# A change to a kernel

A Trainium2 kernel in Tile for eight cores. Each change is traced through the code before it is run; then its result is given, and at the end why.

## The inputs

From the reference program:

~~~python
kernel_name = 'mk_recurrent_d2_jaxref_r8_0e0e1d'
~~~

The reference program's inputs, by name, type and shape, before any split over the cores:

~~~text
L0_attn_x: bfloat16 [4, 1024, 128]
L0_attn_Wk: bfloat16 [128, 128]
L0_attn_Wq: bfloat16 [128, 128]
L0_attn_Wv: bfloat16 [128, 128]
L0_attn_Wa: bfloat16 [128, 128]
L0_attn_Wb: bfloat16 [128, 128]
L0_ffn_w1_w: bfloat16 [512, 128]
L0_ffn_w1_s: bfloat16 [512]
L0_ffn_w2_w: bfloat16 [512, 128]
L0_ffn_w2_s: bfloat16 [512]
L0_ffn_h1_w: bfloat16 [512, 512]
L0_ffn_h1_s: bfloat16 [512]
L0_ffn_h2_w: bfloat16 [512, 512]
L0_ffn_h2_s: bfloat16 [512]
L0_ffn_w3_w: bfloat16 [128, 512]
L0_ffn_w3_s: bfloat16 [128]
L1_attn_Wq: bfloat16 [128, 512]
L1_attn_bq: bfloat16 [512]
L1_attn_Wk: bfloat16 [128, 512]
L1_attn_bk: bfloat16 [512]
L1_attn_Wv: bfloat16 [128, 512]
L1_attn_bv: bfloat16 [512]
L1_attn_Wo: bfloat16 [512, 128]
L1_attn_bo: bfloat16 [128]
L1_attn_alpha: bfloat16 [8, 64]
L1_attn_aug_param: bfloat16 [1, 8, 64]
L1_attn_ln_scale: bfloat16 [128]
L1_attn_ln_bias: bfloat16 [128]
L1_ffn_W_qkv: bfloat16 [128, 384]
L1_ffn_b_qkv: bfloat16 [384]
L1_ffn_W_gate: bfloat16 [128, 8]
L1_ffn_b_gate: bfloat16 [8]
L1_ffn_W_experts: bfloat16 [8, 128, 128]
L1_ffn_b_experts: bfloat16 [8, 128]
~~~

## The kernel

This version passes the check below.

~~~python
from contextlib import ExitStack
import concourse.tile as tile
import concourse.bass as bass
from concourse import mybir
from concourse.libnrt import PhysicalAddress, get_dma_mask_from_physical, logical_to_physical_core_id
from concourse.kernels.custom_comms.operand import DstId, remote_transfer
AF = mybir.ActivationFunctionType
ALU = mybir.AluOpType
AX = mybir.AxisListType
ENG = mybir.EngineType
F32 = mybir.dt.float32
BF = mybir.dt.bfloat16
I32 = mybir.dt.int32
U32 = mybir.dt.uint32
UNSAFE = 4096.0 * 8.0
def input_shard_spec():
    return {"L0_attn_x": (("core_a", "core_b"), "hbm", None)}
def kernel(tc, ins, outs):
    nc = tc.nc
    V, S, G, T = nc.vector, nc.scalar, nc.gpsimd, nc.tensor
    out = outs[0].rearrange("b s d -> (b s) d").rearrange("(r p) d -> p r d", p=128)
    x = ins["L0_attn_x"]
    def bc(ap, shape):
        return ap.to_broadcast(shape)
    with tc.sbuf_pool(name="cst", bufs=1) as cp, tc.sbuf_pool(name="wrk", bufs=2) as wp, \
            ExitStack() as l0x, tc.psum_pool(name="ps", bufs=3) as ps, \
            tc.psum_pool(name="pm", bufs=2) as pmp:
        def sb(name, shape, dt=BF):
            return cp.tile(shape, dt, name=name)
        l0p = l0x.enter_context(tc.sbuf_pool(name="l0", bufs=1))
        def sb0(name, shape, dt=BF):
            return l0p.tile(shape, dt, name=name)
        def psS():
            return ps.tile([128, 2, 512], F32, name="psS", tag="S")
        def psm(shape=(128, 512), dt=F32):
            return pmp.tile(list(shape), dt, name="psm", tag="m")
        xin = sb("xin", [128, 4, 128])
        nc.sync.dma_start(out=xin[:], in_=x[0].rearrange("(t p) d -> p t d", t=4))
        wz = sb("wz", [128, 512])
        V.memset(wz[:], 0.0)
        eps0 = sb("eps0", [128, 1], F32)
        V.memset(eps0[:], 1e-5)
        junk = sb("junk", [128, 4], F32)
        def load(eng, name, shape, src, dt=BF, mk=sb):
            t = mk("w_" + name, shape, dt)
            eng.dma_start(out=t[:], in_=src)
            return t
        r4 = "(p c) i -> p c i"
        w1n = load(S, "w1", [128, 4, 128], ins["L0_ffn_w1_w"].rearrange(r4, c=4), mk=sb0)
        w2n = load(S, "w2", [128, 4, 128], ins["L0_ffn_w2_w"].rearrange(r4, c=4), mk=sb0)
        S.activation(junk[:, 0:1], eps0[:], AF.Sqrt)
        wq0 = load(nc.sync, "wq0", [128, 128], ins["L0_attn_Wq"][:, :], mk=sb0)
        wa0 = load(nc.sync, "wa0", [128, 128], ins["L0_attn_Wa"][:, :], mk=sb0)
        wk0 = load(nc.sync, "wk0", [128, 128], ins["L0_attn_Wk"][:, :], mk=sb0)
        h1n = load(nc.sync, "h1", [128, 4, 512], ins["L0_ffn_h1_w"].rearrange(r4, c=4), mk=sb0)
        scb = sb("scb", [128, 5, 4])
        for k, nm in enumerate(["w1_s", "w2_s"]):
            nc.sync.dma_start(out=scb[:, k, :], in_=ins["L0_ffn_" + nm].rearrange("(p c) -> p c", c=4))
        wb0 = load(nc.sync, "wb0", [128, 128], ins["L0_attn_Wb"][:, :], mk=sb0)
        wv0 = load(nc.sync, "wv0", [128, 128], ins["L0_attn_Wv"][:, :], mk=sb0)
        for k, nm in ((2, "h1_s"), (3, "h2_s")):
            nc.sync.dma_start(out=scb[:, k, :], in_=ins["L0_ffn_" + nm].rearrange("(p c) -> p c", c=4))
        h2n = load(nc.sync, "h2", [128, 4, 512], ins["L0_ffn_h2_w"].rearrange(r4, c=4), mk=sb0)
        w3n = load(nc.sync, "w3", [128, 512], ins["L0_ffn_w3_w"][:, :], mk=sb0)
        nc.sync.dma_start(out=scb[:, 4, 0:1], in_=ins["L0_ffn_w3_s"].rearrange("(p c) -> p c", c=1))
        wqkv = load(nc.sync, "wqkv", [128, 384], ins["L1_ffn_W_qkv"][:, :])
        rows = sb("rows", [1, 1024])
        R_BQKV, R_BG, R_LS, R_LB, R_BO = 0, 384, 512, 640, 768
        for off, src in [(R_BQKV, ins["L1_ffn_b_qkv"]), (R_BG, ins["L1_ffn_b_gate"]), (R_LS, ins["L1_attn_ln_scale"]),
                         (R_LB, ins["L1_attn_ln_bias"]), (R_BO, ins["L1_attn_bo"])]:
            n = src.shape[0]
            nc.sync.dma_start(out=rows[0:1, off:off + n], in_=src[None, :])
        pcb = sb("pcb", [128, 5, 4])
        for k, src in enumerate([ins["L1_attn_bq"], ins["L1_attn_bk"], ins["L1_attn_bv"]]):
            nc.sync.dma_start(out=pcb[:, k, :], in_=src.rearrange("(p c) -> p c", c=4))
        nc.sync.dma_start(out=pcb[:, 3, :], in_=ins["L1_attn_alpha"].rearrange("h d -> (h d)").rearrange("(p c) -> p c", c=4))
        nc.sync.dma_start(out=pcb[:, 4, :], in_=ins["L1_attn_aug_param"].rearrange("o h d -> (o h d)").rearrange("(p c) -> p c", c=4))
        wq1 = load(nc.sync, "wq1", [128, 512], ins["L1_attn_Wq"][:, :])
        wk1 = load(nc.sync, "wk1", [128, 512], ins["L1_attn_Wk"][:, :])
        wv1 = load(nc.sync, "wv1", [128, 512], ins["L1_attn_Wv"][:, :])
        wg = load(nc.sync, "wg", [128, 8], ins["L1_ffn_W_gate"][:, :])
        we = load(nc.sync, "we", [128, 8, 128], ins["L1_ffn_W_experts"].rearrange("e d f -> d e f"))
        wo = load(nc.sync, "wo", [128, 4, 128], ins["L1_attn_Wo"].rearrange(r4, c=4))
        bexp = load(nc.sync, "bexp", [8, 128], ins["L1_ffn_b_experts"][:, :])
        ident = sb("ident", [128, 128])
        G.memset(ident[:], 1.0)
        G.affine_select(out=ident[:], in_=ident[:], compare_op=ALU.is_equal, fill=0.0, base=0, pattern=[[-1, 128]], channel_multiplier=1)
        ones = sb("ones", [128, 128])
        G.memset(ones[:], 1.0)
        u = sb0("u", [128, 8, 129])
        G.memset(u[:, :, 128:129], 1.0)
        mhalf = sb("mhalf", [128, 4], F32)
        G.memset(mhalf[:], -0.5)
        zer4 = sb("zer4", [128, 4], F32)
        G.memset(zer4[:], 0.0)
        wpad = sb("wpad", [128, 2, 16, 32])
        G.memset(wpad[:].bitcast(F32), 0.0)
        brow = sb("brow", [1, 2, 16, 32])
        G.memset(brow[:].bitcast(F32), 0.0)
        vpad = sb("vpad", [128, 8, 16, 32])
        G.memset(vpad[:].bitcast(F32), 0.0)
        G.memset(vpad[:, :, :, 8:9], 1.0)
        ind = sb("ind", [128, 8])
        G.memset(ind[:], 0.125)
        G.affine_select(out=ind[:], in_=ind[:], compare_op=ALU.is_ge, fill=0.0, base=0, pattern=[[-16, 8]], channel_multiplier=1)
        G.affine_select(out=ind[:], in_=ind[:], compare_op=ALU.is_ge, fill=0.0, base=15, pattern=[[16, 8]], channel_multiplier=-1)
        indT = sb("indT", [8, 128])
        G.memset(indT[:], 1.0)
        G.affine_select(out=indT[:], in_=indT[:], compare_op=ALU.is_ge, fill=0.0, base=0, pattern=[[1, 128]], channel_multiplier=-16)
        G.affine_select(out=indT[:], in_=indT[:], compare_op=ALU.is_ge, fill=0.0, base=15, pattern=[[-1, 128]], channel_multiplier=16)
        sel = sb("sel", [8, 8, 128])
        G.memset(sel[:], 1.0)
        G.affine_select(out=sel[:], in_=sel[:], compare_op=ALU.is_equal, fill=0.0, base=0, pattern=[[-1, 8], [0, 128]], channel_multiplier=1)
        iota = sb("iota", [128, 4, 8], F32)
        G.iota(iota[:], pattern=[[0, 4], [1, 8]], base=0, channel_multiplier=0, allow_small_or_imprecise_dtypes=True)
        peerN = sb("peerN", [128, 512])
        peerT = sb("peerT", [128, 512])
        sin = sb("sin", [128, 4], F32)
        gath = sb("gath", [128, 4, 8, 4, 32])
        def evac(eng, dst, src):
            if eng is V:
                V.tensor_copy(dst, src)
            else:
                S.copy(dst, src)
        def transp(dst, blocks, eng):
            pt = psm((128, len(blocks), 128), BF)
            for k, b in enumerate(blocks):
                T.transpose(pt[:, k, :], b, ident[:])
            evac(eng, dst, pt[:])
        with tc.collective(replica_groups=[list(range(8))], shared_outs=[peerN[:], peerT[:], sin[:], gath[:]], sems=7) as cc:
            sem_n, sem_x, sem_s = cc.sems[0:3]
            sem_g = cc.sems[3:7]
            def arms(engines=(ENG.Pool,), n=128):
                for arm in tc.SwitchCoreId(list(engines), n=n):
                    r = arm.logical % 8
                    base = arm.logical % 128 - r
                    odd = arm.node_id_4 & 1 if n == 512 else 0
                    def to(k, arm=arm, base=base, odd=odd):
                        ph = logical_to_physical_core_id(base + k, odd, trn_type="TRN2")
                        pa = PhysicalAddress.from_phys(ph)
                        return [DstId(rid=arm.pa.rid, pnc=pa.pnc)], get_dma_mask_from_physical(arm.pa.phys % 128, ph)
                    yield r, to
            def swap(src, dst, sem):
                for r, to in arms():
                    d, m = to(r ^ 1)
                    cc.remote_dma_fused([remote_transfer(dst_ids=d, dma_engine_mask=m, remote_sem=sem.sem, src=src(r), dst=dst[:])])
                cc.wait_inc(sem, 16, acquire=[dst[:]])
            warm = psS()
            for k in range(8):
                T.matmul(warm[:, k % 2, :], wz[:, 0:128], wz[:], start=True, stop=True)
            def ln_stats(src, st, mv):
                for t in range(4):
                    V.bn_stats(st[:, t, :], src(t))
                    V.bn_aggr(mv[:, t, :], st[:, t, :])
            def ln_apply(src, dst, mv, rs, nmr):
                S.activation(rs[:], mv[:, :, 1], AF.Sqrt, bias=eps0[:])
                V.reciprocal(rs[:], rs[:])
                V.scalar_tensor_tensor(nmr[:], mv[:, :, 0], -1.0, rs[:], ALU.mult, ALU.mult)
                for t in range(4):
                    if t < 2:
                        V.tensor_scalar(dst(t), src(t), mv[:, t, 0:1], rs[:, t:t + 1], ALU.subtract, ALU.mult)
                    else:
                        S.activation(dst(t), src(t), AF.Identity, bias=nmr[:, t:t + 1], scale=rs[:, t:t + 1])
            def small(n):
                return sb("st" + n, [128, 4, 6], F32), sb("mv" + n, [128, 4, 2], F32), sb("rs" + n, [128, 4], F32), sb("nmr" + n, [128, 4], F32)
            xn0 = sb0("xn0", [128, 4, 128])
            xnT = sb("xnT", [128, 512])
            st, mv, rs, nmr = small("0")
            ln_stats(lambda t: xin[:, t, :], st, mv)
            ln_apply(lambda t: xin[:, t, :], lambda t: xn0[:, t, :], mv, rs, nmr)
            S.activation(junk[:, 1:2], rs[:, 0:1], AF.Tanh)
            w12T = sb0("w12T", [128, 8, 128])
            transp(w12T[:, 0:4, :], [w1n[:, c, :] for c in range(4)], V)
            transp(w12T[:, 4:8, :], [w2n[:, c, :] for c in range(4)], V)
            transp(xnT[:].rearrange("d (t p) -> d t p", t=4), [xn0[:, t, :] for t in range(4)], V)
            swap(lambda r: xnT[:], peerN, sem_n)
            pm = psm()
            T.matmul(pm[:, 0:128], wa0[:], wq0[:], start=True, stop=True)
            bT = sb0("bT", [128, 128])
            S.copy(bT[:], pm[:, 0:128])
            pm = psm()
            T.matmul(pm[:, 0:128], bT[:], wk0[:], start=True, stop=True)
            amat = sb0("amat", [128, 128])
            S.copy(amat[:], pm[:, 0:128])
            scf = sb("scf", [128, 6, 4], F32)
            V.tensor_copy(scf[:, 0:2, :], scb[:, 0:2, :])
            V.tensor_scalar(scf[:, 0, :], scf[:, 0, :], 0.5, None, ALU.mult)
            V.tensor_tensor(scf[:, 1, :], scf[:, 0, :], scf[:, 1, :], ALU.mult)
            h0 = sb0("h0", [128, 4, 512])
            def ffn1(c):
                pa = psS()
                T.matmul(pa[:, 0, :], w12T[:, c, :], xnT[:], start=True, stop=True)
                T.matmul(pa[:, 1, :], w12T[:, 4 + c, :], xnT[:], start=True, stop=True)
                sa = wp.tile([128, 512], F32, name="sa", tag="sa")
                S.activation(sa[:], pa[:, 0, :], AF.Tanh, scale=scf[:, 0, c:c + 1])
                V.scalar_tensor_tensor(sa[:], sa[:], 1.0, pa[:, 0, :], ALU.add, ALU.mult)
                V.scalar_tensor_tensor(h0[:, c, :], pa[:, 1, :], scf[:, 1, c:c + 1], sa[:], ALU.mult, ALU.mult)
            ffn1(0)
            pm = psm()
            T.matmul(pm[:], amat[:], xnT[:], start=True, stop=True)
            tT = sb0("tT", [128, 512])
            S.copy(tT[:], pm[:])
            ffn1(1)
            def big_T(wn, name, engs):
                wT = sb0(name, [128, 4, 512])
                for c in range(4):
                    transp(wT[:, c, :].rearrange("p (o f) -> p o f", o=4), [wn[:, o, c::4] for o in range(4)], engs[c])
                return wT
            halvesN = (xnT, peerN)
            prs = []
            def scores(t):
                e = psS()
                for j in range(2):
                    T.matmul(e[:, j, :], tT[:, t * 128:(t + 1) * 128], halvesN[j][:], start=True, stop=True)
                ef = e[:].rearrange("p a b -> p (a b)")
                nm = wp.tile([128, 1], F32, name="nm", tag="nm")
                V.tensor_reduce(nm[:], ef, AX.X, ALU.max, negate=True)
                pr = sb0(f"pr{t}", [128, 1024])
                S.activation(pr[:], ef, AF.Exp, bias=nm[:])
                prs.append(pr)
            ffn1(2)
            ffn1(3)
            h1T = big_T(h1n, "h1T", (S, S, S, S))
            for t in range(4):
                scores(t)
            wbT = sb("wbT", [128, 128])
            transp(wbT[:][:, None, :], [wb0[:]], S)
            pm = psm()
            T.matmul(pm[:, 0:128], wv0[:], wbT[:], start=True, stop=True)
            wvb = sb("wvb", [128, 128])
            S.copy(wvb[:], pm[:, 0:128])
            for hh in range(2):
                pm = psm((128, 4, 128))
                for t in range(4):
                    T.matmul(pm[:, t, :], halvesN[hh][:, t * 128:(t + 1) * 128], wvb[:], start=True, stop=True)
                evac(S if hh == 0 else V, u[:, hh * 4:hh * 4 + 4, 0:128], pm[:])
            V.tensor_copy(scf[:, 2:4, :], scb[:, 2:4, :])
            V.tensor_copy(scf[:, 4, 0:1], scb[:, 4, 0:1])
            h2T = big_T(h2n, "h2T", (V, V, V, V))
            w3s = sb0("w3s", [128, 512])
            G.tensor_scalar(w3s[:], w3n[:], scf[:, 4, 0:1], None, ALU.mult)
            w3T = sb0("w3T", [128, 4, 128])
            transp(w3T[:], [w3s[:, c::4] for c in range(4)], V)
            def hidden(src, wT, k, name):
                h = sb0(name, [128, 4, 512])
                for c2 in range(2):
                    pa = psS()
                    for j in range(2):
                        co = 2 * c2 + j
                        for c in range(4):
                            T.matmul(pa[:, j, :], wT[:, c, co * 128:(co + 1) * 128], src[:, c, :], start=(c == 0), stop=(c == 3))
                    for j in range(2):
                        co = 2 * c2 + j
                        S.activation(h[:, co, :], pa[:, j, :], AF.Gelu, scale=scf[:, k, co:co + 1])
                return h
            hA = hidden(h0, h1T, 2, "hA")
            sraw = sb0("sraw", [128, 4, 128], F32)
            def attn_out(t):
                prT = wp.tile([128, 8, 128], BF, name="prT", tag="prT")
                transp(prT[:], [prs[t][:, k * 128:(k + 1) * 128] for k in range(8)], V)
                so = psm((128, 129))
                for k in range(8):
                    T.matmul(so[:], prT[:, k, :], u[:, k, :], start=(k == 0), stop=(k == 7))
                ri = wp.tile([128, 1], F32, name="ri", tag="ri")
                V.reciprocal(ri[:], so[:, 128:129])
                V.tensor_scalar(sraw[:, t, :], so[:, 0:128], ri[:], 0.5, ALU.mult, ALU.mult)
            for t in range(4):
                attn_out(t)
            hB = hidden(hA, h2T, 3, "hB")
            gp = psm((128, 4, 128))
            for t in range(4):
                for c in range(4):
                    T.matmul(gp[:, t, :], hB[:, c, t * 128:(t + 1) * 128], w3T[:, c, :], start=(c == 0), stop=(c == 3))
            gth = sb0("gth", [128, 4, 128], F32)
            S.activation(gth[:], gp[:], AF.Tanh, scale=0.5)
            S.activation(junk[:, 2:3], gth[:, 0, 0:1], AF.Square)
            sg = sb0("sg", [128, 4, 128], F32)
            V.tensor_tensor(sg[:], gp[:], sraw[:], ALU.mult)
            x1 = sb("x1", [128, 4, 128], F32)
            for a_ in range(2):
                sl = slice(2 * a_, 2 * a_ + 2)
                V.scalar_tensor_tensor(x1[:, sl, :], gth[:, sl, :], 1.0, sg[:, sl, :], ALU.add, ALU.mult)
                V.tensor_tensor(x1[:, sl, :], x1[:, sl, :], xin[:, sl, :], ALU.add)
            pcf = sb("pcf", [128, 5, 4], F32)
            G.tensor_copy(pcf[:], pcb[:])
            dec = sb("dec", [128, 4], F32)
            S.activation(dec[:], pcf[:, 3, :], AF.Tanh, scale=0.5)
            omd = sb("omd", [128, 4], F32)
            G.tensor_scalar(omd[:], dec[:], -0.5, 0.5, ALU.mult, ALU.add)
            G.tensor_scalar(dec[:], dec[:], 0.5, 0.5, ALU.mult, ALU.add)
            haug = sb("haug", [128, 4], F32)
            G.tensor_scalar(haug[:], pcf[:, 4, :], 0.5, 0.0, ALU.mult, ALU.add)
            woh = sb("woh", [128, 4, 128])
            G.tensor_scalar(woh[:], wo[:], 0.5, None, ALU.mult)
            wom = sb("wom", [128, 4, 128])
            for c in range(4):
                G.tensor_scalar(wom[:, c, :], wo[:, c, :], omd[:, c:c + 1], None, ALU.mult)
            G.tensor_copy(wpad[:, :, :, 0:8], wqkv[:, 0:256].rearrange("p (s h d) -> p s h d", s=2, d=8))
            G.tensor_copy(brow[:, :, :, 0:8], rows[0:1, 0:256].rearrange("p (s h d) -> p s h d", s=2, d=8))
            G.memset(brow[:, 1, :, 8:9], 1.0)
            wsq = sb("wsq", [128, 256])
            G.tensor_tensor(wsq[:], wqkv[:, 0:256], wqkv[:, 0:256], ALU.mult)
            bsq = sb("bsq", [1, 256], F32)
            G.tensor_tensor(bsq[:], rows[0:1, 0:256], rows[0:1, 0:256], ALU.mult)
            pm = psm()
            for k in range(8):
                T.matmul(pm[:, k:k + 1], brow[0:1].rearrange("p s h d -> p (s h d)")[:, k * 128:(k + 1) * 128], ones[0:1, 0:1], start=True, stop=True)
            bpad = sb("bpad", [128, 8], F32)
            V.tensor_copy(bpad[:], pm[:, 0:8])
            isq8 = 8.0 ** -0.5
            V.tensor_scalar(bpad[:, 0:4], bpad[:, 0:4], isq8, None, ALU.mult)
            pm = psm()
            T.matmul(pm[0:1, 0:256], ones[:, 0:1], wsq[:], start=True, stop=True)
            nrm = sb("nrm", [1, 64], F32)
            V.tensor_reduce(nrm[:, 0:32], pm[0:1, 0:256].rearrange("p (h d) -> p h d", d=8), AX.X, ALU.add)
            V.tensor_reduce(nrm[:, 32:64], bsq[:].rearrange("p (h d) -> p h d", d=8), AX.X, ALU.add)
            V.tensor_scalar(nrm[:, 0:32], nrm[:, 0:32], 162.0, None, ALU.mult)
            V.scalar_tensor_tensor(nrm[:, 0:32], nrm[:, 32:64], 5.1, nrm[:, 0:32], ALU.mult, ALU.add)
            V.tensor_tensor(nrm[:, 0:16], nrm[:, 0:16], nrm[:, 16:32], ALU.mult)
            flag = sb("flag", [1, 1], I32)
            bmx = sb("bmx", [1, 1], F32)
            V.tensor_reduce(bmx[:], nrm[:, 0:16], AX.X, ALU.max)
            V.tensor_scalar(flag[:], bmx[:], UNSAFE, None, ALU.is_gt)
            unsafe = nc.values_load(flag[0:1, 0:1], engines=(ENG.PE, ENG.DVE), min_val=0, max_val=1)
            pm = psm()
            T.matmul(pm[:, 0:256], ones[0:1, 0:128], rows[0:1, R_LS:R_LS + 256], start=True, stop=True)
            lsb = sb("lsb", [128, 256], F32)
            V.tensor_scalar(lsb[:], pm[:, 0:256], 0.5, None, ALU.mult)
            pm = psm()
            for c in range(4):
                T.matmul(pm[0:1, 0:128], ones[:, 0:1], wo[:, c, :], start=(c == 0), stop=(c == 3))
            bo2 = sb("bo2", [1, 128])
            V.scalar_tensor_tensor(bo2[:], pm[0:1, 0:128], 0.5, rows[0:1, R_BO:R_BO + 128], ALU.mult, ALU.add)
            xn1 = sb("xn1", [128, 4, 128])
            st1, mv1, rs1, nmr1 = small("1")
            ln_stats(lambda t: x1[:, t, :], st1, mv1)
            ln_apply(lambda t: x1[:, t, :], lambda t: xn1[:, t, :], mv1, rs1, nmr1)
            pt = psm((128, 512), BF)
            for t in range(4):
                T.transpose(pt[:, t * 128:(t + 1) * 128], xn1[:, t, :], ident[:])
            xT = sb("xT", [128, 512])
            V.tensor_copy(xT[:, 0:256], pt[:, 0:256])
            S.copy(xT[:, 256:512], pt[:, 256:512])
            S.activation(junk[:, 3:4], xT[:, 511:512], AF.Exp)
            swap(lambda r: xT[:], peerT, sem_x)
            qf = [sb(f"qf{g}", [128, 512]) for g in range(4)]
            kf = [sb(f"kf{g}", [128, 1024]) for g in range(4)]
            halves = (xT, peerT)
            def proj_q(g, eng=V):
                pm = psm()
                T.matmul(pm[:], wpad[:, 0, 4 * g:4 * g + 4, :], xT[:], start=True, stop=True)
                if eng is V:
                    V.tensor_scalar(qf[g][:], pm[:], isq8, bpad[:, g:g + 1], ALU.mult, ALU.add)
                else:
                    S.activation(qf[g][:], pm[:], AF.Identity, bias=bpad[:, g:g + 1], scale=isq8)
            def proj_k(g, hh):
                pm = psm()
                T.matmul(pm[:], wpad[:, 1, 4 * g:4 * g + 4, :], halves[hh][:], start=True, stop=True)
                V.tensor_scalar(kf[g][:, hh * 512:(hh + 1) * 512], pm[:], bpad[:, 4 + g:5 + g], None, ALU.add)
            def proj_v(hh):
                pm = psm()
                for t in range(4):
                    T.matmul(pm[:, t * 128:(t + 1) * 128], halves[hh][:, t * 128:(t + 1) * 128], wqkv[:, 256:384], start=True, stop=True)
                V.tensor_copy(vpad[:, hh * 4:hh * 4 + 4, :, 0:8], pm[:].rearrange("p (t h d) -> p t h d", t=4, d=8))
            def guard(g):
                with tc.If(unsafe > 0):
                    if g == 0:
                        proj_k(0, 1)
                    e = psm()
                    for t in range(4):
                        mt = wp.tile([128, 4, 32], BF, name="mt", tag="mt")
                        nm2 = wp.tile([128, 2], F32, name="nm2", tag="nm2")
                        V.memset(mt[:], 0.0)
                        for hh in range(4):
                            for j in range(2):
                                T.matmul(e[:], qf[g][32 * hh:32 * hh + 32, t * 128:(t + 1) * 128],
                                         kf[g][32 * hh:32 * hh + 32, j * 512:(j + 1) * 512], start=True, stop=True,
                                         tile_position=(32 * hh, 0))
                                V.tensor_reduce(nm2[:, j:j + 1], e[:], AX.X, ALU.max, negate=True)
                            V.tensor_tensor(mt[:, hh, 8:9], nm2[:, 0:1], nm2[:, 1:2], ALU.min)
                        T.matmul(e[:, 0:128], mt[:].rearrange("p a b -> p (a b)"), ident[:], start=True, stop=True)
                        V.tensor_tensor(qf[g][:, t * 128:(t + 1) * 128], qf[g][:, t * 128:(t + 1) * 128], e[:, 0:128], ALU.add)
            l0x.close()
            ppool = l0x.enter_context(tc.sbuf_pool(name="pp", bufs=22))
            s1 = sb("s1", [128, 4, 128], F32)
            moe = sb("moe", [128, 4, 128], F32)
            q1 = sb("q1", [128, 4, 512])
            qk = sb("qk", [128, 4, 512])
            th = sb("th", [128, 4, 512])
            vv = sb("vv", [128, 4, 512])
            stt = sb("stt", [128, 4, 512])
            y = sb("y", [128, 4, 512])
            ab = sb("ab", [128, 512])
            xs = [sb(f"xs{e}", [128, 512]) for e in range(8)]
            se = sb("se", [128, 4], F32)
            oT = [sb(f"oT{g}", [128, 512]) for g in range(4)]
            xo = sb("xo", [128, 4, 4, 32])
            def st_q1(c):
                pm = psm()
                T.matmul(pm[:], wq1[:, c::4], xT[:], start=True, stop=True)
                V.tensor_scalar(q1[:, c, :], pm[:], pcf[:, 0, c:c + 1], None, ALU.add)
            def st_qk(c):
                pm = psm()
                T.matmul(pm[:], wk1[:, c::4], xT[:], start=True, stop=True)
                V.scalar_tensor_tensor(qk[:, c, :], pm[:], pcf[:, 1, c:c + 1], q1[:, c, :], ALU.add, ALU.mult)
            def st_th(c):
                S.activation(th[:, c, :], q1[:, c, :], AF.Tanh, scale=haug[:, c:c + 1])
            ex = sb("ex", [128, 8, 8], F32)
            atg = sb("atg", [128, 8, 8])
            gate = sb("gate", [128, 4, 8], F32)
            atcT = sb("atcT", [8, 2, 512])
            atT, cT = atcT[:, 0, :], atcT[:, 1, :]
            def st_sc():
                sc = psm((128, 8, 8))
                for t in range(4):
                    for c in range(4):
                        T.matmul(sc[:, t, :], qk[:, c, t * 128:(t + 1) * 128], ind[:], start=(c == 0), stop=(c == 3))
                for t in range(4):
                    T.matmul(sc[:, 4 + t, :], xT[:, t * 128:(t + 1) * 128], wg[:], start=True, stop=False)
                    T.matmul(sc[:, 4 + t, :], ones[0:1, 0:128], rows[0:1, R_BG:R_BG + 8], start=False, stop=True)
                mx = wp.tile([128, 8], F32, name="mx8", tag="mx8")
                V.tensor_reduce(mx[:], sc[:], AX.X, ALU.max)
                V.tensor_tensor(ex[:], sc[:], bc(mx[:][:, :, None], [128, 8, 8]), ALU.subtract)
            def st_sm():
                S.activation(ex[:], ex[:], AF.Exp)
                mx = wp.tile([128, 8], F32, name="mx8", tag="mx8")
                V.tensor_reduce(mx[:], ex[:], AX.X, ALU.add)
                V.reciprocal(mx[:], mx[:])
                V.tensor_tensor(atg[:, 0:4, :], ex[:, 0:4, :], bc(mx[:, 0:4][:, :, None], [128, 4, 8]), ALU.mult)
                V.tensor_tensor(gate[:], ex[:, 4:8, :], bc(mx[:, 4:8][:, :, None], [128, 4, 8]), ALU.mult)
            def st_T8():
                pt = psm((8, 2, 512), BF)
                for h in range(2):
                    for t in range(4):
                        T.transpose(pt[:, h, t * 128:(t + 1) * 128], atg[:, 4 * h + t, :], ident[:])
                V.tensor_copy(atcT[:], pt[:])
            def st_ab():
                pm = psm()
                T.matmul(pm[:], indT[:], atT, start=True, stop=True)
                V.tensor_copy(ab[:], pm[:])
            def st_vv(c):
                pm = psm()
                T.matmul(pm[:], wv1[:, c::4], xT[:], start=True, stop=True)
                V.scalar_tensor_tensor(vv[:, c, :], pm[:], pcf[:, 2, c:c + 1], ab[:], ALU.add, ALU.mult)
            def st_scan(c):
                V.tensor_tensor_scan(stt[:, c, :], bc(dec[:, c:c + 1], [128, 512]), vv[:, c, :], 0.0, ALU.mult, ALU.add)
                V.tensor_copy(se[:, c:c + 1], stt[:, c, 511:512])
            def st_send():
                swap(lambda r: (zer4 if r % 2 else se)[:], sin, sem_s)
            def st_scan2(c):
                V.tensor_tensor_scan(stt[:, c, :], bc(dec[:, c:c + 1], [128, 512]), vv[:, c, :], sin[:, c:c + 1], ALU.mult, ALU.add)
                G.tensor_tensor(y[:, c, :], stt[:, c, :], q1[:, c, :], ALU.mult)
            def st_top():
                top = sb("top", [128, 4, 8], F32)
                tix = sb("tix", [128, 4, 8], U32)
                for t in range(4):
                    V.max(top[:, t, :], gate[:, t, :])
                    V.max_index(tix[:, t, :], top[:, t, :], gate[:, t, :])
                tif = sb("tif", [128, 4, 2], F32)
                V.tensor_copy(tif[:], tix[:, :, 0:2])
                eq = sb("eq", [128, 2, 4, 8], F32)
                for k in range(2):
                    V.tensor_tensor(eq[:, k], iota[:], bc(tif[:, :, k:k + 1], [128, 4, 8]), ALU.is_equal)
                    G.tensor_tensor(eq[:, k], eq[:, k], bc(top[:, :, k:k + 1], [128, 4, 8]), ALU.mult)
                G.tensor_tensor(atg[:, 4:8, :], eq[:, 0], eq[:, 1], ALU.add)
            def st_xs(e):
                pm = psm()
                T.matmul(pm[:], sel[:, e, :], cT, start=True, stop=True)
                V.tensor_tensor(xs[e][:], pm[:], xT[:], ALU.mult)
            def st_moe():
                pm = psm((128, 4, 128))
                for t in range(4):
                    tsl = slice(t * 128, (t + 1) * 128)
                    T.matmul(pm[:, t, :], cT[:, tsl], bexp[:], start=True, stop=False)
                    T.matmul(pm[:, t, :], ones[0:1, 0:128], rows[0:1, 256:384], start=False, stop=False)
                    for e in range(8):
                        T.matmul(pm[:, t, :], xs[e][:, tsl], we[:, e, :], start=False, stop=(e == 7))
                V.tensor_copy(moe[:], pm[:])
            st2, mv2, rs2, _ = small("2")
            po_box = []
            def st_po():
                po = psm((128, 4, 128))
                for t in range(4):
                    tsl = slice(t * 128, (t + 1) * 128)
                    for c in range(4):
                        T.matmul(po[:, t, :], y[:, c, tsl], wom[:, c, :], start=(c == 0), stop=False)
                        T.matmul(po[:, t, :], th[:, c, tsl], woh[:, c, :], start=False, stop=False)
                    T.matmul(po[:, t, :], ones[0:1, 0:128], bo2[:], start=False, stop=True)
                ln_stats(lambda t: po[:, t, :], st2, mv2)
                V.tensor_scalar(rs2[:], mv2[:, :, 1], 1e-6, None, ALU.add)
                G.tensor_tensor(rs2[:], rs2[:], mhalf[:], ALU.pow)
                po_box.append(po)
            def st_s1():
                for t in range(4):
                    V.tensor_scalar(s1[:, t, :], po_box[0][:, t, :], mv2[:, t, 0:1], rs2[:, t:t + 1], ALU.subtract, ALU.mult)
                G.tensor_tensor(s1[:], s1[:], bc(lsb[:, 0:128][:, None, :], [128, 4, 128]), ALU.mult)
                G.tensor_tensor(s1[:], s1[:], bc(lsb[:, 128:256][:, None, :], [128, 4, 128]), ALU.add)
            fs = [sb(f"f{g}", [128, 4, 4, 8], F32) for g in range(4)]
            tgs = [sb(f"tg{g}", [128, 4, 32], F32) for g in range(4)]
            def fin_a(g):
                dsl = slice(32 * g, 32 * g + 32)
                pt = psm((128, 4, 4, 32), BF)
                for t in range(4):
                    T.transpose(pt[:, t].rearrange("p a b -> p (a b)"), oT[g][:, t * 128:(t + 1) * 128], ident[:])
                ri = wp.tile([128, 4, 4], F32, name="ri16", tag="ri16")
                V.reciprocal(ri[:], pt[:, :, :, 8])
                V.tensor_tensor(fs[g][:], pt[:, :, :, 0:8], bc(ri[:][:, :, :, None], [128, 4, 4, 8]), ALU.mult)
                ff = fs[g][:].rearrange("p t a b -> p t (a b)")
                V.tensor_tensor(ff, ff, moe[:, :, dsl], ALU.add)
            def fin_b(g):
                dsl = slice(32 * g, 32 * g + 32)
                ff = fs[g][:].rearrange("p t a b -> p t (a b)")
                S.activation(tgs[g][:], ff, AF.Tanh, scale=0.5)
                V.tensor_tensor(ff, ff, s1[:, :, dsl], ALU.mult)
                V.scalar_tensor_tensor(tgs[g][:], tgs[g][:], 1.0, ff, ALU.add, ALU.mult)
                V.tensor_tensor(xo[:, g], tgs[g][:], x1[:, :, dsl], ALU.add)
                for r, to in arms((ENG.Pool, ENG.SP), n=512):
                    d, m = to(0)
                    cc.remote_dma_fused([remote_transfer(dst_ids=d, dma_engine_mask=m, remote_sem=sem_g[g].sem,
                                                         src=xo[:, g], dst=gath[:, g, r])])
                    if r == 0:
                        cc.wait_inc(sem_g[g], 16 * 4 + 8 * 4, acquire=[gath[:, g]])
                        nc.sync.dma_start(out=out[:, :, dsl], in_=gath[:, g].rearrange("p r t d -> p (r t) d"))
            L = lambda f, *a: (lambda: f(*a))
            plan = {
                0: [L(proj_v, 0), L(st_q1, 0)],
                1: [L(proj_k, 0, 1), L(st_qk, 0)],
                2: [L(proj_v, 1), L(st_q1, 1)],
                3: [L(st_qk, 1), L(proj_q, 1), L(st_th, 0)],
                4: [L(proj_k, 1, 0), L(st_q1, 2), L(st_th, 1)],
                5: [L(proj_k, 1, 1)],
                6: [L(st_qk, 2)],
                7: [L(st_q1, 3), L(st_th, 2)],
                8: [L(st_qk, 3)],
                9: [st_sc, L(proj_q, 2), L(st_th, 3)],
                10: [st_sm, L(proj_k, 2, 0)],
                11: [L(proj_k, 2, 1), st_top],
                12: [st_T8],
                13: [st_ab],
                14: [L(st_vv, 0)],
                15: [L(st_vv, 1), L(st_scan, 0)],
                16: [L(st_vv, 2), L(st_scan, 1)],
                17: [L(st_vv, 3), L(st_xs, 0), L(st_scan, 2)],
                18: [L(st_xs, 1), L(proj_q, 3), L(st_scan, 3), st_send],
                19: [L(proj_k, 3, 0), L(st_xs, 2), L(st_xs, 3)],
                20: [L(proj_k, 3, 1), L(st_xs, 4), L(st_scan2, 0)],
                21: [L(st_xs, 5), L(st_scan2, 1)],
                22: [L(st_xs, 6), L(st_scan2, 2)],
                23: [L(st_xs, 7), L(st_scan2, 3)],
                24: [st_moe],
                25: [st_po],
                26: [L(fin_a, 0), st_s1],
                27: [L(fin_a, 1)],
                28: [L(fin_a, 2), L(fin_b, 0)],
                29: [L(fin_b, 1)],
                30: [L(fin_b, 2)],
            }
            pv_plan = {}
            for g in range(3):
                for i in range(4):
                    pv_plan[8 * g + 5 + i] = [8 * g + 2 * i, 8 * g + 2 * i + 1]
            pv_plan.update({28: [24, 25], 29: [26, 27, 28], 30: [29], 31: [30]})
            wins = [(g, k) for g in range(4) for k in range(8)]
            NW = len(wins)
            accs = {}
            def emit_qk(j):
                g, k = wins[j]
                if k == 0:
                    guard(g)
                s_ = [psS(), psS()]
                for hp in (1, 0):
                    for i in range(2):
                        hh = 2 * hp + i
                        T.matmul(s_[hp][:, i, :], kf[g][32 * hh:32 * hh + 32, k * 128:(k + 1) * 128], qf[g][32 * hh:32 * hh + 32, :],
                                 start=True, stop=True, tile_position=(32 * hh, 0))
                return s_
            def emit_pv(j, pp):
                g, k = wins[j]
                if g not in accs:
                    accs[g] = psm()
                for hh in range(4):
                    T.matmul(accs[g][32 * hh:32 * hh + 32, :], vpad[:, k, 4 * g + hh, :], pp[hh // 2][:, hh % 2, :], start=(k == 0), stop=(k == 7),
                             tile_position=(0, 32 * hh))
                if k == 7:
                    if g < 3:
                        V.tensor_copy(oT[g][:], accs[g][:])
                    else:
                        V.tensor_copy(oT[g][:, 0:256], accs[g][:, 0:256])
                        S.copy(oT[g][:, 256:512], accs[g][:, 256:512])
            def emit_exp(s_):
                p_ = ppool.tile([128, 2, 512], BF, name="p_", tag="p_")
                S.activation(p_[:], s_[:], AF.Exp)
                return p_
            with tc.manual_schedule(engines={ENG.PE, ENG.Activation, ENG.DVE}):
                proj_q(0, S)
                proj_k(0, 0)
                cur = emit_qk(0)
                pps = {}
                for j in range(NW):
                    p0 = emit_exp(cur[0])
                    nxt = emit_qk(j + 1) if j + 1 < NW else None
                    p1 = emit_exp(cur[1])
                    pps[j] = (p0, p1)
                    for w in pv_plan.get(j, ()):
                        emit_pv(w, pps.pop(w))
                    for f in plan.get(j, ()):
                        f()
                    cur = nxt
                emit_pv(NW - 1, pps.pop(NW - 1))
                fin_a(3)
                fin_b(3)
~~~

## The check

Each version is built for the chip and then run in the instruction-level simulator with its race detector on. The run must end, and the outputs must be finite and agree with the reference within bounds. A version can fail by a data race, a semaphore race, a deadlock, NaN or inf, wrong values, a read of memory that it has not written, or a refusal by the build. The simulator fills memory that was never written with NaN and refuses most reads of bytes that still belong to an earlier tile. Tile gives a tile its slot at its first write; tiles of one tag take their slots in the order in which the code first writes them, while other ready work may be reordered; a deadlock over slots is found when the kernel is built.

## Change 1, to the kernel above

~~~diff
--- before.py
+++ after.py
@@ -13,6 +13,7 @@
 I32 = mybir.dt.int32
 U32 = mybir.dt.uint32
 UNSAFE = 4096.0 * 8.0
+PIECES = ((0, 1), (2,), (3,))
 def input_shard_spec():
     return {"L0_attn_x": (("core_a", "core_b"), "hbm", None)}
 def kernel(tc, ins, outs):
@@ -116,7 +117,7 @@
         peerN = sb("peerN", [128, 512])
         peerT = sb("peerT", [128, 512])
         sin = sb("sin", [128, 4], F32)
-        gath = sb("gath", [128, 4, 8, 4, 32])
+        gath = [sb(f"gath{i}", [128, 8, 4, 32 * len(gs)]) for i, gs in enumerate(PIECES)]
         def evac(eng, dst, src):
             if eng is V:
                 V.tensor_copy(dst, src)
@@ -127,9 +128,9 @@
             for k, b in enumerate(blocks):
                 T.transpose(pt[:, k, :], b, ident[:])
             evac(eng, dst, pt[:])
-        with tc.collective(replica_groups=[list(range(8))], shared_outs=[peerN[:], peerT[:], sin[:], gath[:]], sems=7) as cc:
+        with tc.collective(replica_groups=[list(range(8))], shared_outs=[peerN[:], peerT[:], sin[:]] + [t[:] for t in gath], sems=3 + len(PIECES)) as cc:
             sem_n, sem_x, sem_s = cc.sems[0:3]
-            sem_g = cc.sems[3:7]
+            sem_g = cc.sems[3:]
             def arms(engines=(ENG.Pool,), n=128):
                 for arm in tc.SwitchCoreId(list(engines), n=n):
                     r = arm.logical % 8
@@ -309,6 +310,8 @@
             V.tensor_copy(bpad[:], pm[:, 0:8])
             isq8 = 8.0 ** -0.5
             V.tensor_scalar(bpad[:, 0:4], bpad[:, 0:4], isq8, None, ALU.mult)
+            mrow = sb("mrow", [128, 3, 512], F32)
+            G.tensor_copy(mrow[:], bc(bpad[:, 1:4][:, :, None], [128, 3, 512]))
             pm = psm()
             T.matmul(pm[0:1, 0:256], ones[:, 0:1], wsq[:], start=True, stop=True)
             nrm = sb("nrm", [1, 64], F32)
@@ -322,6 +325,11 @@
             V.tensor_reduce(bmx[:], nrm[:, 0:16], AX.X, ALU.max)
             V.tensor_scalar(flag[:], bmx[:], UNSAFE, None, ALU.is_gt)
             unsafe = nc.values_load(flag[0:1, 0:1], engines=(ENG.PE, ENG.DVE), min_val=0, max_val=1)
+            zrow = sb0("zrow", [128, 512])
+            G.memset(zrow[:].bitcast(F32), 0.0)
+            dpow = sb("dpow", [128, 4, 512])
+            for c in range(4):
+                V.tensor_tensor_scan(dpow[:, c, :], bc(dec[:, c:c + 1], [128, 512]), zrow[:], 1.0, ALU.mult, ALU.add)
             pm = psm()
             T.matmul(pm[:, 0:256], ones[0:1, 0:128], rows[0:1, R_LS:R_LS + 256], start=True, stop=True)
             lsb = sb("lsb", [128, 256], F32)
@@ -350,7 +358,7 @@
                 pm = psm()
                 T.matmul(pm[:], wpad[:, 0, 4 * g:4 * g + 4, :], xT[:], start=True, stop=True)
                 if eng is V:
-                    V.tensor_scalar(qf[g][:], pm[:], isq8, bpad[:, g:g + 1], ALU.mult, ALU.add)
+                    V.scalar_tensor_tensor(qf[g][:], pm[:], isq8, mrow[:, g - 1, :], ALU.mult, ALU.add)
                 else:
                     S.activation(qf[g][:], pm[:], AF.Identity, bias=bpad[:, g:g + 1], scale=isq8)
             def proj_k(g, hh):
@@ -362,24 +370,28 @@
                 for t in range(4):
                     T.matmul(pm[:, t * 128:(t + 1) * 128], halves[hh][:, t * 128:(t + 1) * 128], wqkv[:, 256:384], start=True, stop=True)
                 V.tensor_copy(vpad[:, hh * 4:hh * 4 + 4, :, 0:8], pm[:].rearrange("p (t h d) -> p t h d", t=4, d=8))
-            def guard(g):
+            def guard():
                 with tc.If(unsafe > 0):
-                    if g == 0:
-                        proj_k(0, 1)
-                    e = psm()
-                    for t in range(4):
-                        mt = wp.tile([128, 4, 32], BF, name="mt", tag="mt")
-                        nm2 = wp.tile([128, 2], F32, name="nm2", tag="nm2")
-                        V.memset(mt[:], 0.0)
-                        for hh in range(4):
-                            for j in range(2):
-                                T.matmul(e[:], qf[g][32 * hh:32 * hh + 32, t * 128:(t + 1) * 128],
-                                         kf[g][32 * hh:32 * hh + 32, j * 512:(j + 1) * 512], start=True, stop=True,
-                                         tile_position=(32 * hh, 0))
-                                V.tensor_reduce(nm2[:, j:j + 1], e[:], AX.X, ALU.max, negate=True)
-                            V.tensor_tensor(mt[:, hh, 8:9], nm2[:, 0:1], nm2[:, 1:2], ALU.min)
-                        T.matmul(e[:, 0:128], mt[:].rearrange("p a b -> p (a b)"), ident[:], start=True, stop=True)
-                        V.tensor_tensor(qf[g][:, t * 128:(t + 1) * 128], qf[g][:, t * 128:(t + 1) * 128], e[:, 0:128], ALU.add)
+                    for g in range(4):
+                        if g > 0:
+                            proj_q(g)
+                            proj_k(g, 0)
+                        proj_k(g, 1)
+                        e = psm()
+                        for t in range(4):
+                            tsl = slice(t * 128, (t + 1) * 128)
+                            mt = wp.tile([128, 4, 32], BF, name="mt", tag="mt")
+                            nm2 = wp.tile([128, 2], F32, name="nm2", tag="nm2")
+                            V.memset(mt[:], 0.0)
+                            for hh in range(4):
+                                for j in range(2):
+                                    T.matmul(e[:], qf[g][32 * hh:32 * hh + 32, tsl], kf[g][32 * hh:32 * hh + 32, j * 512:(j + 1) * 512],
+                                             start=True, stop=True, tile_position=(32 * hh, 0))
+                                    V.tensor_reduce(nm2[:, j:j + 1], e[:], AX.X, ALU.max, negate=True)
+                                V.tensor_tensor(mt[:, hh, 8:9], nm2[:, 0:1], nm2[:, 1:2], ALU.min)
+                            T.matmul(e[:, 0:128], mt[:].rearrange("p a b -> p (a b)"), ident[:], start=True, stop=True)
+                            dst = qf[0][:, tsl] if g == 0 else mrow[:, g - 1, tsl]
+                            V.tensor_tensor(dst, dst, e[:, 0:128], ALU.add)
             l0x.close()
             ppool = l0x.enter_context(tc.sbuf_pool(name="pp", bufs=22))
             s1 = sb("s1", [128, 4, 128], F32)
@@ -390,11 +402,11 @@
             vv = sb("vv", [128, 4, 512])
             stt = sb("stt", [128, 4, 512])
             y = sb("y", [128, 4, 512])
+            wos = sb("wos", [128, 4, 128])
             ab = sb("ab", [128, 512])
             xs = [sb(f"xs{e}", [128, 512]) for e in range(8)]
             se = sb("se", [128, 4], F32)
             oT = [sb(f"oT{g}", [128, 512]) for g in range(4)]
-            xo = sb("xo", [128, 4, 4, 32])
             def st_q1(c):
                 pm = psm()
                 T.matmul(pm[:], wq1[:, c::4], xT[:], start=True, stop=True)
@@ -442,14 +454,17 @@
                 pm = psm()
                 T.matmul(pm[:], wv1[:, c::4], xT[:], start=True, stop=True)
                 V.scalar_tensor_tensor(vv[:, c, :], pm[:], pcf[:, 2, c:c + 1], ab[:], ALU.add, ALU.mult)
+            def st_pq(c):
+                G.tensor_tensor(dpow[:, c, :], dpow[:, c, :], q1[:, c, :], ALU.mult)
             def st_scan(c):
                 V.tensor_tensor_scan(stt[:, c, :], bc(dec[:, c:c + 1], [128, 512]), vv[:, c, :], 0.0, ALU.mult, ALU.add)
-                V.tensor_copy(se[:, c:c + 1], stt[:, c, 511:512])
+                G.tensor_copy(se[:, c:c + 1], stt[:, c, 511:512])
+                G.tensor_tensor(y[:, c, :], stt[:, c, :], q1[:, c, :], ALU.mult)
             def st_send():
                 swap(lambda r: (zer4 if r % 2 else se)[:], sin, sem_s)
-            def st_scan2(c):
-                V.tensor_tensor_scan(stt[:, c, :], bc(dec[:, c:c + 1], [128, 512]), vv[:, c, :], sin[:, c:c + 1], ALU.mult, ALU.add)
-                G.tensor_tensor(y[:, c, :], stt[:, c, :], q1[:, c, :], ALU.mult)
+            def st_wos():
+                for c in range(4):
+                    G.tensor_scalar(wos[:, c, :], wom[:, c, :], sin[:, c:c + 1], None, ALU.mult)
             def st_top():
                 top = sb("top", [128, 4, 8], F32)
                 tix = sb("tix", [128, 4, 8], U32)
@@ -484,6 +499,7 @@
                     tsl = slice(t * 128, (t + 1) * 128)
                     for c in range(4):
                         T.matmul(po[:, t, :], y[:, c, tsl], wom[:, c, :], start=(c == 0), stop=False)
+                        T.matmul(po[:, t, :], dpow[:, c, tsl], wos[:, c, :], start=False, stop=False)
                         T.matmul(po[:, t, :], th[:, c, tsl], woh[:, c, :], start=False, stop=False)
                     T.matmul(po[:, t, :], ones[0:1, 0:128], bo2[:], start=False, stop=True)
                 ln_stats(lambda t: po[:, t, :], st2, mv2)
@@ -495,65 +511,69 @@
                     V.tensor_scalar(s1[:, t, :], po_box[0][:, t, :], mv2[:, t, 0:1], rs2[:, t:t + 1], ALU.subtract, ALU.mult)
                 G.tensor_tensor(s1[:], s1[:], bc(lsb[:, 0:128][:, None, :], [128, 4, 128]), ALU.mult)
                 G.tensor_tensor(s1[:], s1[:], bc(lsb[:, 128:256][:, None, :], [128, 4, 128]), ALU.add)
-            fs = [sb(f"f{g}", [128, 4, 4, 8], F32) for g in range(4)]
-            tgs = [sb(f"tg{g}", [128, 4, 32], F32) for g in range(4)]
-            def fin_a(g):
-                dsl = slice(32 * g, 32 * g + 32)
-                pt = psm((128, 4, 4, 32), BF)
-                for t in range(4):
-                    T.transpose(pt[:, t].rearrange("p a b -> p (a b)"), oT[g][:, t * 128:(t + 1) * 128], ident[:])
-                ri = wp.tile([128, 4, 4], F32, name="ri16", tag="ri16")
+            fs = [sb(f"f{i}", [128, 4, 4 * len(gs), 8], F32) for i, gs in enumerate(PIECES)]
+            tgs = [sb(f"tg{i}", [128, 4, 32 * len(gs)], F32) for i, gs in enumerate(PIECES)]
+            xo = [sb(f"xo{i}", [128, 4, 32 * len(gs)]) for i, gs in enumerate(PIECES)]
+            def fin_a(i):
+                gs = PIECES[i]
+                ng = len(gs)
+                dsl = slice(32 * gs[0], 32 * (gs[-1] + 1))
+                pt = psm((128, 4, 4 * ng, 32), BF)
+                for t in range(4):
+                    for k, g in enumerate(gs):
+                        T.transpose(pt[:, t, 4 * k:4 * k + 4].rearrange("p a b -> p (a b)"), oT[g][:, t * 128:(t + 1) * 128], ident[:])
+                ri = wp.tile([128, 4, 4 * ng], F32, name="ri16", tag=f"ri16_{ng}")
                 V.reciprocal(ri[:], pt[:, :, :, 8])
-                V.tensor_tensor(fs[g][:], pt[:, :, :, 0:8], bc(ri[:][:, :, :, None], [128, 4, 4, 8]), ALU.mult)
-                ff = fs[g][:].rearrange("p t a b -> p t (a b)")
+                V.tensor_tensor(fs[i][:], pt[:, :, :, 0:8], bc(ri[:][:, :, :, None], [128, 4, 4 * ng, 8]), ALU.mult)
+                ff = fs[i][:].rearrange("p t a b -> p t (a b)")
                 V.tensor_tensor(ff, ff, moe[:, :, dsl], ALU.add)
-            def fin_b(g):
-                dsl = slice(32 * g, 32 * g + 32)
-                ff = fs[g][:].rearrange("p t a b -> p t (a b)")
-                S.activation(tgs[g][:], ff, AF.Tanh, scale=0.5)
+            def fin_b(i):
+                gs = PIECES[i]
+                dsl = slice(32 * gs[0], 32 * (gs[-1] + 1))
+                ff = fs[i][:].rearrange("p t a b -> p t (a b)")
+                S.activation(tgs[i][:], ff, AF.Tanh, scale=0.5)
                 V.tensor_tensor(ff, ff, s1[:, :, dsl], ALU.mult)
-                V.scalar_tensor_tensor(tgs[g][:], tgs[g][:], 1.0, ff, ALU.add, ALU.mult)
-                V.tensor_tensor(xo[:, g], tgs[g][:], x1[:, :, dsl], ALU.add)
+                V.scalar_tensor_tensor(tgs[i][:], tgs[i][:], 1.0, ff, ALU.add, ALU.mult)
+                V.tensor_tensor(xo[i][:], tgs[i][:], x1[:, :, dsl], ALU.add)
                 for r, to in arms((ENG.Pool, ENG.SP), n=512):
                     d, m = to(0)
-                    cc.remote_dma_fused([remote_transfer(dst_ids=d, dma_engine_mask=m, remote_sem=sem_g[g].sem,
-                                                         src=xo[:, g], dst=gath[:, g, r])])
+                    cc.remote_dma_fused([remote_transfer(dst_ids=d, dma_engine_mask=m, remote_sem=sem_g[i].sem,
+                                                         src=xo[i][:], dst=gath[i][:, r])])
                     if r == 0:
-                        cc.wait_inc(sem_g[g], 16 * 4 + 8 * 4, acquire=[gath[:, g]])
-                        nc.sync.dma_start(out=out[:, :, dsl], in_=gath[:, g].rearrange("p r t d -> p (r t) d"))
+                        cc.wait_inc(sem_g[i], 16 * 4 + 8 * 4, acquire=[gath[i][:]])
+                        nc.sync.dma_start(out=out[:, :, dsl], in_=gath[i][:].rearrange("p r t d -> p (r t) d"))
             L = lambda f, *a: (lambda: f(*a))
             plan = {
                 0: [L(proj_v, 0), L(st_q1, 0)],
-                1: [L(proj_k, 0, 1), L(st_qk, 0)],
+                1: [L(proj_k, 0, 1), L(st_qk, 0), L(st_pq, 0)],
                 2: [L(proj_v, 1), L(st_q1, 1)],
-                3: [L(st_qk, 1), L(proj_q, 1), L(st_th, 0)],
-                4: [L(proj_k, 1, 0), L(st_q1, 2), L(st_th, 1)],
-                5: [L(proj_k, 1, 1)],
-                6: [L(st_qk, 2)],
-                7: [L(st_q1, 3), L(st_th, 2)],
-                8: [L(st_qk, 3)],
-                9: [st_sc, L(proj_q, 2), L(st_th, 3)],
-                10: [st_sm, L(proj_k, 2, 0)],
-                11: [L(proj_k, 2, 1), st_top],
-                12: [st_T8],
-                13: [st_ab],
-                14: [L(st_vv, 0)],
-                15: [L(st_vv, 1), L(st_scan, 0)],
-                16: [L(st_vv, 2), L(st_scan, 1)],
-                17: [L(st_vv, 3), L(st_xs, 0), L(st_scan, 2)],
-                18: [L(st_xs, 1), L(proj_q, 3), L(st_scan, 3), st_send],
-                19: [L(proj_k, 3, 0), L(st_xs, 2), L(st_xs, 3)],
-                20: [L(proj_k, 3, 1), L(st_xs, 4), L(st_scan2, 0)],
-                21: [L(st_xs, 5), L(st_scan2, 1)],
-                22: [L(st_xs, 6), L(st_scan2, 2)],
-                23: [L(st_xs, 7), L(st_scan2, 3)],
-                24: [st_moe],
-                25: [st_po],
-                26: [L(fin_a, 0), st_s1],
-                27: [L(fin_a, 1)],
-                28: [L(fin_a, 2), L(fin_b, 0)],
+                3: [L(st_qk, 1), L(st_q1, 2), L(st_th, 0), L(st_pq, 1)],
+                4: [L(st_qk, 2), L(st_q1, 3), L(st_th, 1), L(st_pq, 2)],
+                5: [L(proj_q, 1), L(st_th, 2), L(st_pq, 3)],
+                6: [L(proj_k, 1, 0)],
+                7: [L(st_qk, 3), L(st_th, 3)],
+                8: [st_sc],
+                9: [st_sm, L(proj_q, 2), L(proj_k, 1, 1)],
+                10: [st_top],
+                11: [L(proj_k, 2, 0), st_T8],
+                12: [st_ab, L(proj_k, 2, 1)],
+                13: [L(st_vv, 0)],
+                14: [L(st_vv, 1), L(st_scan, 0)],
+                15: [L(proj_k, 3, 0), L(st_scan, 1)],
+                16: [L(st_vv, 2)],
+                17: [L(st_vv, 3), L(st_scan, 2)],
+                18: [L(st_xs, 0), L(st_scan, 3), st_send],
+                19: [L(st_xs, 1), L(st_xs, 2)],
+                20: [L(st_xs, 3), L(proj_q, 3), st_wos],
+                21: [L(st_xs, 4)],
+                22: [st_po],
+                23: [L(st_xs, 5), st_s1],
+                24: [L(st_xs, 6)],
+                25: [L(st_xs, 7), L(proj_k, 3, 1)],
+                26: [st_moe],
+                27: [L(fin_a, 0)],
+                28: [L(fin_b, 0), L(fin_a, 1)],
                 29: [L(fin_b, 1)],
-                30: [L(fin_b, 2)],
             }
             pv_plan = {}
             for g in range(3):
@@ -565,8 +585,6 @@
             accs = {}
             def emit_qk(j):
                 g, k = wins[j]
-                if k == 0:
-                    guard(g)
                 s_ = [psS(), psS()]
                 for hp in (1, 0):
                     for i in range(2):
@@ -594,6 +612,7 @@
             with tc.manual_schedule(engines={ENG.PE, ENG.Activation, ENG.DVE}):
                 proj_q(0, S)
                 proj_k(0, 0)
+                guard()
                 cur = emit_qk(0)
                 pps = {}
                 for j in range(NW):
@@ -607,5 +626,5 @@
                         f()
                     cur = nxt
                 emit_pv(NW - 1, pps.pop(NW - 1))
-                fin_a(3)
-                fin_b(3)
+                fin_a(2)
+                fin_b(2)
~~~

### Trace

1. Diff in order.
- `PIECES`: three output pieces, covering groups (0,1), (2,), (3,).
- `gath`: a list of three tiles, with `sems=3 + len(PIECES)` = 6 and `sem_g = cc.sems[3:]`, three entries.
- New `mrow` [128,3,512] F32, written by GpSimd from `bpad`.
- New `zrow` (pool l0) and `dpow` [128,4,512], written by four DVE scans.
- `proj_q` on DVE reads `mrow[:, g - 1, :]` as a tensor instead of a `bpad` scalar.
- `guard()` runs once over all groups, before `emit_qk(0)`, and writes `qf[0]` or `mrow`.
- New `wos`. `xo` becomes a list.
- `st_pq` and `st_wos` are added and `st_scan2` is removed; `y` is now written in `st_scan`.
- `st_po` gains matmuls of `dpow` by `wos`.
- `fin_a`/`fin_b` go by piece.
- `plan` is reordered: `st_po` moves to 22, `st_s1` to 23, `st_moe` to 26. `pv_plan` is untouched.

2. Are the pieces consistent? Piece 0 has width 64: `gath[0]` is [128,8,4,64] and `xo[0]` is [128,4,64], matching `gath[i][:, r]`. Its `dsl` is 0:64; piece 1 is 64:96 and piece 2 is 96:128. In total `gath` still holds 8192 bytes per partition. `fin_a(0)` makes `pt` (128,4,8,32) BF = 1024 × 2 = 2048 bytes, exactly one bank. The transpose target `pt[:, t, 4*k:4*k+4]` is 128 contiguous elements. The `ri16_{ng}` tags keep the two sizes apart. Three pieces meet three semaphores, each waited once for 16·4 + 8·4 = 96, and each piece still has one transfer per core.

3. `mrow`: `G.tensor_copy` reads `bpad[:, 1:4]` in SBUF, which GpSimd may access, after `bpad[:, 0:4]` has been scaled by `isq8`. `scalar_tensor_tensor` then has one PSUM input (`pm`) and one SBUF input, within the one-PSUM-tensor rule that the Trainium skill's PSUM page gives for VectorE. Index `g - 1` is 0..2 for g = 1..3; g = 0 uses the ScalarE branch with `bpad`. The values equal the former bias.

4. Does the merged guard keep its meaning? For g = 1..3 it projects q and both k halves, takes the maxima and adds the negated maxima to `mrow[:, g - 1, tsl]`. Later `proj_q(g)` recomputes q with that row. For g = 0 it corrects `qf[0]` directly, and the plan does not recompute `qf[0]`. `qf` and `kf` are written before they are read inside the block. At most two `psm` tiles are live: each projection tile ends before the `e` of that group is first written, and the previous `e` is finished by then.

5. Scan algebra: `dpow` has initial 1.0, multiplies by `dec` and adds zero, so column t holds dec^(t+1). The former second scan was the zero-state scan plus dec^(t+1)·`sin`. `st_pq` multiplies `dpow` by `q1`; `wos` is `wom` scaled per partition by `sin`. So `y·wom + dpow·wos` equals the former product. The order is `st_q1` at 0, 2, 3, 4 and `st_pq` at 1, 3, 4, 5: q1(c) is written first each time. `st_send` at 18 precedes `st_wos` at 20, which precedes `st_po` at 22. `zrow` is in l0 and its readers precede `l0x.close()`.

6. Key and query order. `emit_qk(j + 1)` is issued in trip j before that trip's plan.
- Group 0, window 4: issued at j=3; `proj_k(0,1)` at 1.
- Group 1, window 8: issued at j=7; `proj_q(1)` at 5, `proj_k(1,0)` at 6. Window 12 is issued at j=11; `proj_k(1,1)` at 9.
- Group 2, window 16: issued at j=15; projections at 9, 11, 12.
- Group 3, window 24: issued at j=23; `proj_k(3,0)` at 15, `proj_q(3)` at 20. Window 28 is issued at j=27; `proj_k(3,1)` at 25.
Each write precedes its reader.

7. Space: the growth is mainly `mrow` 6144 + `dpow` 4096 + `wos` 1024 bytes in cst and 1024 for `zrow` in l0. A rough total of cst, about 125 KiB, plus either l0 (about 56 KiB) or the 22 × 2 KiB `pp` tiles, plus wrk, stays well below 208 KiB.

8. PSUM slots of tag "m": `pmp` has `bufs=2`. How long is each accumulator live? `pv_plan[8 * g + 5 + i]` gives for g=2: j=21 [16,17], 22 [18,19], 23 [20,21], 24 [22,23]. `accs[g] = psm()` is first written at j=21 by `emit_pv(16)`, and its last read is `V.tensor_copy(oT[g][:], accs[g][:])` after `emit_pv(23)` at j=24. One of the two slots is therefore occupied from trip 21 through trip 24.

9. What else holds a slot there? At j=21 `st_xs(4)` takes the second slot and its DVE multiply frees it. At j=22, `emit_pv(18)` and `emit_pv(19)` are followed by `st_po`: `po = psm((128, 4, 128))` takes the second slot. `po` goes into `po_box` and is read last by `st_s1`, through `po_box[0][:, t, :]`. So after trip 22 both slots are held: `accs[2]` and `po`.

10. Trip 23 is `23: [L(st_xs, 5), st_s1]`, with `st_xs` first. Its `pm = psm()` and `T.matmul(pm[:], sel[:, e, :], cT, ...)` need a third "m" tile. Can either holder end before that matmul?
- `po` ends after the DVE `tensor_scalar` ops of `st_s1`. In DVE program order these follow `V.tensor_tensor(xs[e][:], pm[:], xT[:], ALU.mult)` of `st_xs(5)`, which waits for that same matmul.
- `accs[2]` ends after the evacuation at trip 24, which needs `emit_pv(22)` and `emit_pv(23)`; on PE these come after the `st_xs(5)` matmul.

11. Might the scheduler move `st_s1` ahead? The loop is inside `tc.manual_schedule(engines={ENG.PE, ENG.Activation, ENG.DVE})`, which names both PE and DVE, and the tag's tiles are first written in code order. Even a scheduler allowed to advance `st_s1` would need DVE order broken; the named engines exclude that. The cycle is closed: matmul → slot → `st_s1` → DVE multiply → matmul.

12. Did the earlier plan have such an overlap? There `st_po` stood at 25, after `accs[2]` ended at 24, and `fin_a(0)` ahead of `st_s1` at 26 found the second slot free; `accs[3]` began only at 28. Moving `st_po` into 21..24, with an `st_xs` tile first written between it and `st_s1`, creates the third claim.

13. Other stretches: `accs[1]` lives over 13..16, where each plan item holds one short-lived tile. At 8, `st_sc` follows the end of `accs[0]` in the same trip. From 28, `accs[3]` shares with `fin_a(1)` and `fin_a(2)` one at a time. Only trip 23 needs three.

14. Weighing: operands, values, indices and semaphores close. The slot cycle at trip 23 does not depend on timing, and arises when slots are assigned, before any simulated data could be wrong. The expected first failure is a deadlock over the "m" PSUM slots, found while the kernel is built.

Verdict before the run: it deadlocks (chance of passing: 4 in 100).

### Result

The version deadlocked.

~~~text
concourse.bass_interp.DeadlockException: Deadlock detected!
Tile psm_2154 (needed by I-2155, InstMatmult from kernel.py::483) is waiting for a slot of tag 'm' of pool 'pm' (bufs=2); all of that tag's slots are held by psm_2043, psm_2073.
If the tiles on a line above must be live at the same time, raise bufs= for their tag or give some of them another tag.
Core 0, ins I-2156, InstTensorTensor from kernel.py::484 deadlocked waiting for instruction I-2155, InstMatmult from kernel.py::483 to complete in instruction I-2156
Core 0, ins I-2157, InstTensorScalarPtr from kernel.py::511 deadlocked waiting for instruction I-2156, InstTensorTensor from kernel.py::484 to start in instruction I-2157
Core 0, ins I-2158, InstTensorScalarPtr from kernel.py::511 deadlocked waiting for instruction I-2157, InstTensorScalarPtr from kernel.py::511 to start in instruction I-2158
Core 0, ins I-2159, InstTensorScalarPtr from kernel.py::511 deadlocked waiting for instruction I-2158, InstTensorScalarPtr from kernel.py::511 to start in instruction I-2159
Core 0, ins I-2161, InstTensorTensor from kernel.py::512 deadlocked waiting for instruction I-2158, InstTensorScalarPtr from kernel.py::511 to complete in instruction I-2161
Core 0, ins I-2161, InstTensorTensor from /op
~~~

## Trying a fix

Step 10 found it. I-2155 (line 483) is the `st_xs(5)` matmul wanting psm_2154; psm_2043 and psm_2073 are likely `accs[2]` and `po`. I-2156 and I-2157 (lines 484, 511) are the DVE multiply and `st_s1`. The repair must put `st_s1` first; PSUM has no ninth bank. The message is cut.

~~~diff
--- before.py
+++ after.py
@@ -568,5 +568,5 @@
                 21: [L(st_xs, 4)],
                 22: [st_po],
-                23: [L(st_xs, 5), st_s1],
+                23: [st_s1, L(st_xs, 5)],
                 24: [L(st_xs, 6)],
                 25: [L(st_xs, 7), L(proj_k, 3, 1)],
~~~

`st_s1` needs only `po`, `mv2` and `rs2`, all produced from trip 22, so DVE can release `po` before the `st_xs(5)` matmul takes its slot. `accs[2]` keeps the other slot until trip 24, and `st_moe` and the `fin_a` calls follow singly. Every value and count stays. The remaining risk is a fault hidden so far: a race around `dpow`, `mrow` or the merged guard, or bf16 rounding of the split scan. The walk found none, so passing is likely. Chance of passing: 88 in 100.

The patched version passed the check.

The run confirms that `[st_s1, L(st_xs, 5)]` cures the slot cycle with the change kept; it was not run on a chip. It gives up starting the `st_xs(5)` matmul before the reads of `po`. "must put `st_s1` first" is too strong: `st_xs(5)` in trip 21 would avoid the third claim too. "needs only `po`, `mv2` and `rs2`" leaves out `lsb`, ready earlier. No other trip needs mending.

## Why change 1 failed

Tile gives a tile its slot at its first write, as the section on the check states, and the slot comes free only after its holder's last use.

In the first kernel `st_po` stood at 25, after `accs[2]` ended at 24, and `accs[3]` began at 28. That left a slot for `fin_a(0)` between `st_po` and `st_s1`.

On a chip. The build stops while the instructions are being ordered, so no program exists and nothing reaches a chip.

The trace in hindsight. The verdict of deadlock was right. Steps 8 to 10 decided it, and they hold.

Step 4 claims too much in one place: the first matmul into `e` reads only the half of `kf[g]` that `proj_k(g, 0)` wrote, so the tile of `proj_k(g, 1)` need not have ended by then; two slots are still enough there. The range in step 12 is one trip too wide: in trip 24 `accs[2]` is evacuated before the plan of that trip, so `st_po` there would not overlap it. Step 11 took the written order from the line naming `manual_schedule`, and the message bears that out. The space total of step 7 was rough, but the patched version has the same tiles and they fit.

The patched version differs from the failing one in the order of trip 23 alone, so its pass agrees with step 13's "Only trip 23 needs three" and with the closed steps on `mrow`, `dpow` and the semaphores. The trace named no second fault, and the run showed none.

To carry over. When a change moves a stage whose PSUM tile stays live into a later stage, count the tag's live tiles trip by trip against `bufs`, including accumulators that span trips. In each trip, check whether the reads that free a slot stand, on an engine kept in written order, behind a first write that needs that slot or behind an instruction that waits for that write.
